# A change to a kernel

A Trainium2 kernel in raw Bass. Each change is traced through the code before it is run; then its result is given, and at the end why.

## The inputs

From the reference program:

~~~python
kernel_name = 'mk_macaron_d1_jaxref_r8_190ac3'
~~~

The reference program's inputs, by name, type and shape:

~~~text
L0_attn_queries: float32 [16, 256, 128]
L0_attn_keys: float32 [1, 512, 128]
L0_attn_values: float32 [1, 512, 128]
L0_attn_Wq_w: float32 [128, 128]
L0_attn_Wq_b: float32 [128]
L0_attn_Wk_w: float32 [128, 128]
L0_attn_Wk_b: float32 [128]
L0_attn_Wv_w: float32 [128, 128]
L0_attn_Wv_b: float32 [128]
L0_ffn_ln_scale: float32 [128]
L0_ffn_ln_bias: float32 [128]
L0_ffn_gate_w: float32 [8, 128]
L0_ffn_Wg: float32 [8, 128, 256]
L0_ffn_Wu: float32 [8, 128, 256]
L0_ffn_Wd: float32 [8, 256, 128]
L0_ffn_sWg: float32 [128, 256]
L0_ffn_sWu: float32 [128, 256]
L0_ffn_sWd: float32 [256, 128]
~~~

## The kernel

This version passes the check below. Parts that the changes do not touch are left out, as marked.

~~~python
from contextlib import ExitStack
import numpy as np
import concourse.bass as bass
from concourse import mybir
F32 = mybir.dt.float32
F32R = mybir.dt.float32r
BF16 = mybir.dt.bfloat16
U32 = mybir.dt.uint32
ALU = mybir.AluOpType
ACT = mybir.ActivationFunctionType
AX = mybir.AxisListType
P = 128
NB, S, H = 16, 256, 128
KEYS, NH, DH = 512, 16, 8
NE, INTER = 8, 256
LN_EPS, TOPK_EPS = 1e-5, 1e-5
GT = 4
GTOK = GT * P
NG = NB * S // GTOK
# ... lines 20 to 22 left out
HI, HJ = 4, 4
MAX_HI, MAX_LO = 24, 25
ROW, ROW_ID, ROW_W = 144, 128, 129
CELL = 128
BLK = 2
PASSES = 4
# ... lines 29 to 34 left out
NOWHERE = 1 << 20
BATCHES = ((0, (0, 1)), (0, (2, 3)), (1, (4, 5)), (1, (6, 7)),
           (2, (0, 1)), (2, (2, 3)), (3, (4,)), (3, (5, 6)), (3, (7,)))
FIRST_OF = tuple(next(n for n, (q, _) in enumerate(BATCHES) if q == p) for p in range(PASSES)) + (len(BATCHES),)
FIRST_BATCHES = FIRST_OF[2]
BT = 2 * GT
NTT = NG * GT
RT = 27
TB = 14
HALVES = 2 * NG
# ... lines 45 to 51 stand in the diff
NUM_MOVES, DEN_MOVES = 16 * 8, 16 * 4
LN_VAR, LN_STEPS = 7, 10
def build(nc, d):
    with ExitStack() as ctx:
        def sb(name, shape, dt=F32):
            return ctx.enter_context(nc.sbuf_tensor(name, shape, dt))
        def sem(name):
            return ctx.enter_context(nc.semaphore(name))
        psum = ctx.enter_context(nc.psum_tensor("psum", [P, 8, 512], F32))
        x = sb("x", [P, NG, GTOK])
# ... lines 62 to 64 left out
        zrow = sb("zrow", [P, 2, NG * GT, ROW])
# ... lines 66 to 73 left out
        stats = sb("stats", [P, NTT, 6])
        ln_tmp = sb("ln_tmp", [P, 4, BT])
        neg_mean, var, var_eps, rstd, shift, rstd2 = (sb(n, [P, NTT]) for n in ("neg_mean", "var", "var_eps", "rstd", "shift", "rstd2"))
        var2 = sb("var2", [P, 3, BT])
        minus_half = sb("minus_half", [P, BT])
        eps = sb("eps", [P, BT])
# ... lines 80 to 84 left out
        ones = sb("ones", [P, P])
        ones_b = sb("ones_b", [P, P], BF16)
        before = sb("before", [P, P], BF16)
        rev = sb("rev", [P, NE])
        base = sb("base", [P, 2, NE])
        lower = sb("lower", [1, NE, NE])
        by_tile = sb("by_tile", [1, 16])
        tile_no = sb("tile_no", [1, NC])
        r_a, r_b, r_c, r_d, r_p = (sb(f"r_{c}", [P, BT, NE]) for c in "abcdp")
        first_e, second_e = sb("first_e", [P, BT, NE]), sb("second_e", [P, BT, NE])
# ... lines 95 to 100 stand in the diff
        t_n, t_nt, t_end, t_pad = (sb(f"t_{n}", [1, NE]) for n in ("n", "nt", "end", "pad"))
        t_cmp = sb("t_cmp", [1, NE, 16])
        t_le = sb("t_le", [1, NE, NE])
        t_ge, t_gx = sb("t_ge", [1, NC, NE]), sb("t_gx", [1, NC, NE])
        t_et, t_st, t_dt, t_ec, t_row = (sb(f"t_{n}", [1, NC]) for n in ("et", "st", "dt", "ec", "row"))
        table = sb("table", [1, 2, 3, NC], U32)
        k_stack = sb("k_stack", [P, HI, KEYS], F32R)
        v_pad = sb("v_pad", [P, KB, HI, HJ, 32])
        wq_hi = sb("wq_hi", [P, HI, P], F32R)
        wq_lo = sb("wq_lo", [P, HI, P], F32R)
# ... lines 111 to 131 left out
        a_neg_mean, a_var_eps, a_rstd, a_shift = (sb(f"a_{n}", [P, GT]) for n in ("neg_mean", "var_eps", "rstd", "shift"))
# ... lines 133 to 147 left out
        def ycomb(g, k):
            return zrow[:, k, g * GT:(g + 1) * GT, 0:H]
        in_g, in_c, in_k, in_pad = sem("in_gates"), sem("in_consts"), sem("in_attention"), sem("in_pad")
        in_x = [sem(f"in_x{g}") for g in range(NG)]
        in_w = [sem(f"in_w{e}") for e in range(NE + 1)]
        gates_scaled, ones_set, pool_set = sem("gates_scaled"), sem("ones_set"), sem("pool_set")
        gates_summed, sums_read = sem("gates_summed"), sem("sums_read")
        k_projected, v_projected = sem("k_projected"), sem("v_projected")
        k_ready, k_step, ident_rounded = sem("k_ready"), sem("k_step"), sem("ident_rounded")
        wq_rounded, wq_split, v_ready, v_padded = sem("wq_rounded"), sem("wq_split"), sem("v_ready"), sem("v_padded")
# ... lines 158 to 164 stand in the diff
        slot_out = [sem(f"slot_out{r}") for r in range(YRING)]
        gu_copied = sem("gate_up_copied")
        gate_ready, up_ready, silu_ready, h_ready = sem("gate_ready"), sem("up_ready"), sem("silu_ready"), sem("h_ready")
        down_done, shared_added, y_scaled = sem("down_done"), sem("shared_added"), sem("y_scaled")
        comb_in, comb_half, combined = [sem(f"comb_in{g}") for g in range(NG)], sem("comb_half"), sem("combined")
        ln_stat, ln_step, ln_done = sem("ln_stat"), sem("ln_step"), sem("ln_done")
        s_filled, s_freed = sem("s_filled"), sem("s_freed")
        m_filled, m_freed = sem("m_filled"), sem("m_freed")
        q_rounded, q_ready = sem("q_rounded"), sem("q_ready")
        y_rounded, y_split, y_added = sem("y_rounded"), sem("y_split"), sem("y_added")
        max_hi, max_lo = sem("max_hi"), sem("max_lo")
        av_done, acc_copied = sem("av_done"), sem("acc_copied")
        num_placed, den_placed = sem("num_placed"), sem("den_placed")
        recip_stored, rden_placed = sem("recip_stored"), sem("rden_placed")
        recip_done, att_done, x_attended = sem("recip_done"), sem("att_done"), sem("x_attended")
        stored = sem("stored")
# ... lines 181 to 188 left out
        def tiles_of(n):
            groups = BATCHES[n][1]
            return slice(groups[0] * GT, (groups[-1] + 1) * GT)
        def phase_of(n):
            return BATCHES[n][0] // 2
        def tiles_before(n):
            return sum(len(groups) * GT for _, groups in BATCHES[:n])
        def moments(ph, groups):
            return [("BM", ph, g, t) for g in groups for t in range(GT)]
        def spread_z(n):
            return [("BZ", n, tau) for tau in range(tiles_of(n).start, tiles_of(n).stop)]
        def turns(n, doubles=True):
            ph, groups = phase_of(n), BATCHES[n][1]
            return [e for g in groups for e in [("ZT", ph, g), ("LG", n, g)]] + ([("BD", ph, g) for g in groups] if doubles else [])
        def scatters(n):
            return [("SC", n, tau) for tau in range(tiles_of(n).start, tiles_of(n).stop)]
        def step(what, last, beside=()):
# ... lines 206 to 211 left out
            return out + list(beside)
        def down(what):
            return [("DN", what)] if what and (what[0] == "T" or what[2] % 2) else []
        def steps(order, beside, last=None):
            out = []
            for what in order:
                out += step(what, last, beside.get(what, ()))
                last = what
            return out
        def first_tiles(ph):
            G = 2 * NT * ph
            return [("WG", G), ("WG", G + 1), ("TU", G), ("TU", G + 1)]
        def halves(ph, k0, k1):
            return [("H", ph, k) for k in range(k0, k1)]
# ... lines 226 to 231 stand in the diff
        def route_of(n, count):
            return [("R", n)] * count
        def tabulate_of(q, count):
            return [("TB", q)] * count
        def with_halves(ph, k, G0, G1, behind):
            out = []
            for G in range(G0, G1):
                out += tiles(G, G + 1)
                if G - G0 in behind:
# ... lines 241 to 245 left out
        for n in range(FIRST_BATCHES):
            first += moments(0, BATCHES[n][1]) + variance_of(n) + [("BR", n), ("BR2", n)] + (spread_z(0) + [("GATES",)] if n == 0 else [])
        def turn_of(n, m):
            return [("ZT", 0, BATCHES[n][1][m])], [("LG", n, BATCHES[n][1][m])]
        (za, la), (zb, lb), z1 = turn_of(0, 0), turn_of(0, 1), spread_z(1)
        first += [("IDS",)] + za + z1[:GT] + la + zb + z1[GT:] + lb + [("BD", 0, g) for g in BATCHES[0][1]] + turn_of(1, 0)[0]
        for n in range(FIRST_BATCHES):
            first += route_of(n, R0) + [("EX", n)]
            if n + 1 < FIRST_BATCHES:
                (_, la), (zb, lb) = turn_of(n + 1, 0), turn_of(n + 1, 1)
                first += la + zb + [("POS", n)] + lb + route_of(n, R1) + [("BD", 0, g) for g in BATCHES[n + 1][1]]
            else:
                first += [("POS", n), ("KEY", 2), ("KEY", 3), ("KEYV",)] + route_of(n, R1)
            first += scatters(0) if n == 0 else [("KEY", 0), ("CNT", 0)] if n == 1 else [("KEY", 1)] if n == 2 else [("CNT", 1)]
            first += spread_z(n + 2) + turn_of(n + 2, 0)[0] if n + 2 < FIRST_BATCHES else []
# ... lines 261 to 264 left out
        first += steps(halves(0, 0, EARLY), {("H", 0, k): split[k - 1:k] + (sc[k - 4:k - 3] if k >= 4 else []) for k in range(1, EARLY)})
# ... lines 266 to 273 left out
        for G, evs in ((NT + 4, [("CB", 0)] + [("MOM", 0, t) for t in range(GT)]), (NT + 5, [("LN", 0)]), (NT + 6, [("CB", 1)]), (NT + 7, [("Z", 0)]),
# ... lines 275 to 277 left out
            beside["T", G] += evs
        first += steps(with_halves(0, EARLY, 0, NT, (1, 4, 7, 10)) + tiles(NT, 2 * NT), beside, ("H", 0, EARLY - 1)) + down(("T", 2 * NT - 1))
# ... lines 280 to 282 left out
        NK = HI * KB * NG
        behind_m = [None] * (4 * NK)
        behind_s = [None] * (2 * NK)
        at_end = [[] for _ in range(NK)]
        def fill(places, at, evs):
            for ev in evs:
                while at < len(places) and places[at] is not None:
                    at += 1
                if at < len(places):
                    places[at] = ev
                else:
                    left_over.append(ev)
                at += 1
            return at
        left_over = []
        for g in range(NG - 1):
            fill(behind_m, 4 * PER_GROUP * g, [("MOM", g + 1, t) for t in range(GT)])
# ... lines 300 to 311 stand in the diff
            at_end[quiet(k + 1)].append(("BR2", n))
            k += 2
            for m, g in enumerate(groups):
                k = fill(behind_s, 2 * k, spread_z(n)[m * GT:(m + 1) * GT]) // 2
                at_end[k].append(("ZT", 1, g))
# ... lines 317 to 323 stand in the diff
            for ev in scatters(n):
                k = quiet(k + 1)
                (at_end[k] if k < NK else late).append(ev)
        k = 0
        for g in range(PG, NG):
            for half in range(2):
                k = quiet(k + 2)
                at_end[k].append(("CP", g, half))
        assert not left_over
        def step_events(k):
# ... lines 334 to 337 left out
            for jp in range(2):
                out = []
                per = len(m) // 4
                for n in (2 * jp, 2 * jp + 1):
                    out += m[per * n:per * n + per] + ([behind_m[4 * k + n]] if behind_m[4 * k + n] else [])
# ... lines 343 to 359 left out
            return out + at_end[k]
# ... lines 361 to 364 left out
        m, n = len(BATCHES) - 2, len(BATCHES) - 1
        second = late + [("BR", m), ("BR2", m)] + spread_z(m)
        r_m, r_n, sc, tb = route_of(m, R1), route_of(n, R1), scatters(m), tabulate_of(3, TB)
        za, la, zb, lb = [[e] for e in turns(m, False)]
        chain = {("H", 1, 1): za, ("H", 1, 2): la + zb, ("H", 1, 3): [("RECIP", NG - 1)] + lb + [("BD", 1, g) for g in BATCHES[m][1]], ("H", 1, 4): route_of(m, 8),
                 ("H", 1, 5): route_of(m, R0 - 8) + [("EX", m)], ("H", 1, 6): [("POS", m)], ("H", 1, 7): [("POST", NG - 1)] + r_m,
                 ("H", 1, 8): moments(1, BATCHES[n][1]) + variance_of(n) + sc[0:1],
                 ("H", 1, 9): [("BR", n), ("BR2", n)] + sc[1:2], ("H", 1, 10): sc[2:4] + first_tiles(1), ("H", 1, 11): spread_z(n) + sc[4:5]}
# ... lines 373 to 375 left out
        for at, evs in ((0, [("ZT", 1, NG - 1)] + sc[5:6]), (1, [("LG", n, NG - 1), ("BD", 1, NG - 1)] + sc[6:7]), (2, route_of(n, 8) + sc[7:8]),
                        (3, route_of(n, R0 - 8) + [("EX", n)]), (4, [("CNT", 3), ("POS", n)] + tb[:5]), (5, tb[5:10]), (6, tb[10:] + r_n[:2]), (7, r_n[2:7]), (8, r_n[7:]),
                        (9, sc_n[0:1]), (10, sc_n[1:2]), (11, sc_n[2:3]), (12, sc_n[3:4])):
            beside["T", 2 * NT + at] += evs
        for g in range(PG):
            beside["T", 3 * NT + 8 + 2 * g] += [("CF", g)]
        second += steps(with_halves(1, 12, 2 * NT, 3 * NT, (9, 15)) + tiles(3 * NT, 4 * NT), beside, ("H", 1, 11)) + down(("T", 4 * NT - 1))
# ... lines 383 to 386 left out
        freed_of = {e: n for n, e in enumerate(e for e in ring_uses if e[0] != "M")}
# ... lines 388 to 395 left out
        step_at, down_at = list(step_of), list(down_of)
        assert len(step_at) == 2 * STEPS and len(down_at) == 2 * (NG + 2 * NT)
        before_tiles = first[:first.index(("GU", ("T", 0)))]
        in_step = [("LG", 1, 3), None, ("LG", 2, 4), ("POS", 1), ("LG", 2, 5), ("LG", 3, 6), ("POS", 2), ("LG", 3, 7), ("KEY", 1), None, ("POS", 3),
                   ("KEY", 3), ("CNT", 1)] + [("GU", what) for what in halves(0, 0, EARLY)]
        paced = {ev: of for ev, of in zip((e for e in before_tiles if e[0] == "SC" and e[2] > 1), in_step) if of}
        half = None
        for ev in second[:second.index(("GU", ("T", 2 * NT)))]:
# ... lines 404 to 430 left out
        def _(sp):
# ... lines 432 to 434 left out
            def load(to, of, done):
                sp.dma_start(to, d[of]).then_inc(done, 16)
# ... lines 437 to 464 left out
            def pad(q):
                sp.wait_ge(tab_step, (q + 1) * TB)
# ... lines 467 to 469 left out
            def load_tiles(q, n0, n1):
                for n in range(n0, n1):
                    G = q * NT + n
                    if n == 0:
                        sp.wait_ge(padded[q], NE * 16)
                        sp.wait_ge(in_pad, 32)
                        sp.wait_ge(dispatched[q], LANDED)
# ... lines 477 to 494 left out
            def place(g):
                if g:
                    sp.wait_ge(x_attended, g)
                for n, of in ((0, acc_a), (1, acc_b)):
                    sp.wait_ge(acc_copied, 2 * g + (n + 1))
                    for i in range(2):
                        to = (2 * n + i) * HJ * DH
                        sp.dma_start(den_c[to:to + HJ * DH, :],
                                     of[half + DH * i:P:2 * half, :]).then_inc(den_placed, 16)
                    for j in range(HJ):
                        sp.dma_start(num[32 * j + n * half:32 * j + (n + 1) * half, :],
                                     of[32 * j:32 * j + half, :]).then_inc(num_placed, 16)
# ... lines 507 to 509 left out
                for j in range(HJ):
                    sp.dma_start(rden[32 * j:32 * j + 32, :],
                                 d["recip"][:, j, :].unsqueeze(1).broadcast_to([HI, DH, GTOK])).then_inc(rden_placed, 16)
# ... lines 513 to 543 left out
        def _(pe):
# ... lines 545 to 556 left out
            def claim(ev):
                if use_of[ev] >= 2:
# ... lines 559 to 561 left out
                    else:
                        pe.wait_ge(s_freed, freed_of[last] + 1)
# ... lines 564 to 570 left out
            def logits(n, g):
                ph = phase_of(n)
                pe.wait_ge(s_freed, freed_of["ZT", ph, g] + 1)
# ... lines 574 to 577 left out
            def positions(n):
                bt = len(BATCHES[n][1]) * GT
                if n == 0:
                    pe.wait_ge(in_c, IN_C)
                pe.wait_ge(rt_step, n * RT + 15)
# ... lines 583 to 592 left out
            def count(q):
                n = FIRST_OF[q + 1]
                pe.wait_ge(rt_step, (n - 1) * RT + 15)
# ... lines 596 to 612 left out
            def gate_up(what):
                k = step_of[what]
                if what[0] == "H":
                    _, ph, half = what
                    g, i = divmod(half, 2)
                    if half == 0:
# ... lines 619 to 622 left out
                        else:
                            pe.wait_ge(m_freed, len(max_of))
                            pe.wait_ge(s_freed, freed_of["S", NK - 1, 1] + 1)
                    if i == 0:
                        pe.wait_ge(s_freed, freed_of["ZT", ph, g] + 1)
                else:
                    G = what[1]
                    pe.wait_ge(s_freed, freed_of["TU", G] + 1)
# ... lines 631 to 683 left out
            def run(order):
                for ev in order:
                    kind = ev[0]
                    if kind == "S":
                        _, k, jp = ev
                        u, kb = divmod(k, KB)
                        if kb == 0 and jp == 0:
                            pe.wait_ge(s_freed, freed_of["MT", u] + 1)
# ... lines 692 to 741 left out
                    elif kind == "AV":
# ... lines 743 to 745 left out
                        pe.wait_ge(s_freed, freed_of["S", k, 1] + 1)
# ... lines 747 to 777 left out
        def _(act):
            def normalise(n, tau):
                groups = BATCHES[n][1]
                if tau == tiles_of(n).start:
                    act.wait_ge(shift_done, n + 1)
                    if phase_of(n):
                        act.wait_ge(dispatched[BATCHES[n][0] - 2], LANDED)
# ... lines 785 to 789 left out
            def double_z(ph, g):
                act.wait_ge(z_done, ph * NG + g + 1)
                nc.scalar.copy(zrow[:, 1, g * GT:(g + 1) * GT, 0:H], zrow[:, 0, g * GT:(g + 1) * GT, 0:H]).then_inc(z_doubled, 1)
            def exps(n):
                bt = len(BATCHES[n][1]) * GT
                act.wait_ge(rt_step, n * RT + 4)
                nc.scalar.activation(r_p[:, 0:bt], r_d[:, 0:bt], ACT.Exp).then_inc(exp_done, 1)
                act.wait_ge(rt_step, n * RT + 9)
                nc.scalar.activation(r_e2[:, 0:bt], r_2[:, 0:bt], ACT.Exp).then_inc(exp_done, 1)
# ... lines 799 to 805 left out
            def pad_values():
                act.wait_ge(v_ready, 1)
                act.wait_ge(pool_set, POOL_SETS)
# ... lines 809 to 818 left out
            def scale_y(what):
# ... lines 820 to 823 left out
                for b in range(BLK):
                    last = nc.scalar.activation(yrow[:, G % YRING, b, :], psum[:, Y_BANK[n % 2], b * H:(b + 1) * H], ACT.Copy,
                                                scale=slots_of(G)[:, b, ROW_W:ROW_W + 1])
                last.then_inc(y_scaled, 1)
            def run(order):
                for ev in order:
# ... lines 830 to 833 left out
                    if kind == "S":
# ... lines 835 to 840 left out
                        nc.scalar.activation(probs[:, k % PRING, 2 * jp:2 * jp + 2, :], psum[:, b:b + 2, :], ACT.Exp,
                                             scale=float(DH) ** -0.5).then_inc(s_freed, 1)
                    elif kind == "PROJ":
# ... lines 844 to 848 left out
                        nc.scalar.activation(q_first[:, u % 2, :], bank(b), ACT.Relu, bias=bq_first[:, i:i + 1],
                                             scale=first_row).then_inc(s_freed, 1)
                    elif kind == "YT":
                        act.wait_ge(y_split, ev[1])
                        nc.scalar.copy(a_zT[:], bank(b)).then_inc(s_freed, 1)
                    elif kind == "MT":
                        u = ev[1]
                        if u >= 2:
                            act.wait_ge(s_freed, freed_of["S", KB * (u - 2) + KB - 1, 1] + 1)
                        nc.scalar.copy(q_full[:, u % 2, :], bank(b)).then_inc(s_freed, 1)
# ... lines 859 to 871 left out
                    elif kind == "ZT":
# ... lines 873 to 875 left out
                        nc.scalar.copy(zT_of(ph, g), bank(b)).then_inc(s_freed, 1)
                    elif kind == "LG":
                        _, n, g = ev
                        if n:
                            act.wait_ge(rt_step, (n - 1) * RT + 1)
                        at = (g - BATCHES[n][1][0]) * GT * NE
                        nc.scalar.copy(logits_sb[:, at:at + GT * NE], psum[:, b, 0:GT * NE]).then_inc(s_freed, 1)
                    elif kind == "POS":
                        n = ev[1]
                        if n:
                            act.wait_ge(rt_step, (n - 1) * RT + 22)
                        cols = len(BATCHES[n][1]) * GT * NE
                        nc.scalar.copy(pos_sb[:, 0:cols], psum[:, b, 0:cols]).then_inc(s_freed, 1)
                    elif kind == "CNT":
                        if ev[1]:
                            act.wait_ge(tab_step, TB)
                        nc.scalar.copy(t_n[:], psum[0:1, b, 0:NE]).then_inc(s_freed, 1)
# ... lines 893 to 898 left out
                    elif kind == "TU":
# ... lines 900 to 902 left out
                        nc.scalar.copy(zslot_T[:, G % 2, :], psum[:, b, 0:BLK * CELL]).then_inc(s_freed, 1)
# ... lines 904 to 915 left out
        def _(dve):
            tt, ts = nc.vector.tensor_tensor, nc.vector.tensor_scalar
            stt, cp = nc.vector.scalar_tensor_tensor, nc.vector.tensor_copy
            reduce = nc.vector.tensor_reduce
            def spread(v, n):
                return v.unsqueeze(2).broadcast_to([*v.shape, n])
            nc.vector.memset(ones[:], 1.0).then_inc(ones_set, 1)
            def moments(ph, g, t):
                if t == 0:
                    if ph == 0:
                        dve.wait_ge(in_x[g], 16)
                    else:
                        dve.wait_ge(x_attended, g + 1)
                nc.vector.bn_stats(stats[:, g * GT + t, :], token_tile(x, g * GT + t)).then_inc(stat_done, 1)
            def variance(n):
                T = tiles_of(n)
                bt = T.stop - T.start
# ... lines 933 to 938 stand in the diff
                yield
                tt(m2, m2_e, m2_o, ALU.add).then_inc(var_step, 1)
                yield
                dve.wait_ge(var_step, n * LN_VAR + 3)
                ts(neg_mean[:, T], total, -0.5, None, ALU.mult).then_inc(var_step, 1)
                yield
                stt(out=apart2, in0=apart, scalar=0.25, in1=apart, op0=ALU.mult, op1=ALU.mult).then_inc(var_step, 1)
                yield
                dve.wait_ge(var_step, n * LN_VAR + 5)
                stt(out=var[:, T], in0=m2, scalar=1.0 / H, in1=apart2, op0=ALU.mult, op1=ALU.add).then_inc(var_step, 1)
                yield
                dve.wait_ge(var_step, n * LN_VAR + 6)
                ts(var_eps[:, T], var[:, T], LN_EPS, None, ALU.add).then_inc(var_step, 1)
                yield
            variances = [variance(n) for n in range(len(BATCHES))]
            def scale_gates():
                dve.wait_ge(in_g, IN_G)
                ts(gate_s[:, 0, :], gate_t[:], ln_scale[:], None, ALU.mult).then_inc(gates_scaled, 1)
                ts(gate_s[:, 1, :], gate_t[:], ln_bias[:], None, ALU.mult).then_inc(gates_scaled, 1)
                dve.wait_ge(gates_summed, 1)
                cp(gate_sum[:].rearrange("p a e -> p (a e)"), psum[:, GS_BANK, 0:2 * NE]).then_inc(sums_read, 1)
            def route(n):
                T = tiles_of(n)
                bt = T.stop - T.start
                rev_t = rev[:].unsqueeze(1).broadcast_to([P, bt, NE])
                a, b, c, dd = r_a[:, 0:bt], r_b[:, 0:bt], r_c[:, 0:bt], r_d[:, 0:bt]
                e1, e2 = first_e[:, 0:bt], second_e[:, 0:bt]
                v1, v2 = r_1[:, 0:bt], r_2[:, 0:bt]
                def done(ins):
                    ins.then_inc(rt_step, 1)
                def after(step):
# ... lines 970 to 975 stand in the diff
                done(tt(a, logits_sb[:, 0:bt * NE].rearrange("p (t e) -> p t e", e=NE), spread(rstd2[:, T], NE), ALU.mult))
                yield
                after(1)
                done(tt(b, a, gate_sum[:, 1, :].unsqueeze(1).broadcast_to([P, bt, NE]), ALU.add))
                yield
                after(2)
                done(reduce(v1, b, AX.X, ALU.max))
                yield
                after(3)
                done(tt(dd, b, spread(v1, NE), ALU.subtract))
                yield
                after(4)
                done(stt(out=a, in0=dd, scalar=0.0, in1=rev_t, op0=ALU.is_equal, op1=ALU.mult))
                yield
                after(5)
                done(reduce(v1, a, AX.X, ALU.max))
                yield
                after(6)
                done(tt(e1, rev_t, spread(v1, NE), ALU.is_equal))
                yield
                after(7)
                done(stt(out=b, in0=e1, scalar=-1e30, in1=dd, op0=ALU.mult, op1=ALU.add))
                yield
                after(8)
                done(reduce(v2, b, AX.X, ALU.max))
                yield
                after(9)
                done(tt(a, b, spread(v2, NE), ALU.is_equal))
                yield
                after(10)
                done(tt(c, a, rev_t, ALU.mult))
                yield
                after(11)
                done(reduce(v1, c, AX.X, ALU.max))
                yield
                after(12)
                done(tt(e2, rev_t, spread(v1, NE), ALU.is_equal))
                yield
                after(13)
                done(tt(chosen[:, 0:bt], e1, e2, ALU.add))
                yield
                after(14)
                with nc.allow_low_precision("counts up to 12 are exact"):
                    done(reduce(chosen_sum[:, BATCHES[n][0] % 2, n - FIRST_OF[BATCHES[n][0]], :], chosen[:, 0:bt].rearrange("p t e -> p e t"), AX.X, ALU.add))
                yield
                dve.wait_ge(exp_done, 2 * n + 2)
                done(reduce(r_sum[:, 0:bt], r_p[:, 0:bt], AX.X, ALU.add))
                yield
                after(16)
                done(stt(out=r_3[:, 0:bt], in0=r_sum[:, 0:bt], scalar=TOPK_EPS, in1=r_e2[:, 0:bt], op0=ALU.mult, op1=ALU.add))
                yield
                after(17)
                done(ts(r_4[:, 0:bt], r_3[:, 0:bt], 1.0, None, ALU.add))
                yield
                after(18)
                done(nc.vector.reciprocal(r_5[:, 0:bt], r_4[:, 0:bt]))
                yield
                after(19)
                if phase_of(n):
                    dve.wait_ge(dispatched[BATCHES[n][0] - 2], LANDED)
                done(ts(zrow[:, 0, T, ROW_W], r_5[:, 0:bt], 0.5, None, ALU.mult))
                yield
                after(20)
                done(tt(zrow[:, 1, T, ROW_W], zrow[:, 0, T, ROW_W], r_e2[:, 0:bt], ALU.mult))
                yield
                dve.wait_ge(s_freed, freed_of["POS", n] + 1)
                done(tt(a, pos_sb[:, 0:bt * NE].rearrange("p (t e) -> p t e", e=NE),
                        base[:, BATCHES[n][0] % 2, :].unsqueeze(1).broadcast_to([P, bt, NE]), ALU.add))
                yield
                after(22)
                done(tt(b, e1, a, ALU.mult))
                yield
                after(23)
                done(reduce(slot_f[:, 0, 0:bt], b, AX.X, ALU.add))
                yield
                done(tt(c, e2, a, ALU.mult))
                yield
                after(25)
                done(reduce(slot_f[:, 1, 0:bt], c, AX.X, ALU.add))
                yield
                after(26)
                done(cp(slot[:, :, T], slot_f[:, :, 0:bt]))
                yield
            routes = [route(n) for n in range(len(BATCHES))]
            def tabulate(q):
                def done(ins):
                    ins.then_inc(tab_step, 1)
                def after(step):
                    dve.wait_ge(tab_step, q * TB + step)
                dve.wait_ge(s_freed, freed_of["CNT", q] + 1)
                done(tt(t_cmp[:], spread(t_n[:], 16), by_tile[:].unsqueeze(1).broadcast_to([1, NE, 16]), ALU.is_gt))
                yield
                after(1)
                done(reduce(t_nt[:], t_cmp[:], AX.X, ALU.add))
                yield
                after(2)
                done(tt(t_le[:], t_nt[:].unsqueeze(1).broadcast_to([1, NE, NE]), lower[:], ALU.mult))
                yield
                after(3)
                done(reduce(t_end[:], t_le[:], AX.X, ALU.add))
                yield
                after(4)
                ends = t_end[:].unsqueeze(1).broadcast_to([1, NC, NE])
                done(tt(t_ge[:], ends, spread(tile_no[:], NE), ALU.is_le))
                yield
                after(5)
# ... lines 1082 to 1104 left out
            def split_keys(n):
                if n == 0:
                    dve.wait_ge(k_ready, 2 * HI)
                    dve.wait_ge(in_k, IN_K)
                    tt(k_fp, k_fp, k_stack[:].bitcast(F32), ALU.subtract).then_inc(k_step, 1)
                elif n == 1:
                    dve.wait_ge(k_step, 1)
                    ts(k_fp, k_fp, k_lo_part, None, ALU.mult).then_inc(k_step, 1)
                else:
                    dve.wait_ge(k_step, 2)
                    stt(out=k_stack[:], in0=k_stack[:].bitcast(F32), scalar=k_hi_part, in1=k_fp, op0=ALU.mult, op1=ALU.add).then_inc(k_step, 1)
            def add_value_bias():
                dve.wait_ge(in_k, IN_K)
                dve.wait_ge(v_projected, 1)
                tt(v_fp, bank(G_BANK[0]).rearrange("p (k c) -> p k c", k=KB), bv[:].unsqueeze(1).broadcast_to([P, KB, H]),
                   ALU.add).then_inc(v_ready, 1)
            def split_wq(n):
                if n == 0:
                    cp(wq_hi[:], wq_raw).then_inc(wq_rounded, 1)
                else:
                    dve.wait_ge(wq_rounded, 1)
                    tt(wq_lo[:], wq_raw, wq_hi[:].bitcast(F32), ALU.subtract).then_inc(wq_split, 1)
            def product(what):
# ... lines 1128 to 1132 left out
                tt(h[:, k % 2, :], silu[:, k % 2, :], bank(U_BANK[k % 2]), ALU.mult).then_inc(h_ready, 1)
            def add_shared(what):
                g, n = what[2] // 2, down_of[what]
                dve.wait_ge(down_done, n + 1)
                stt(out=x[:, g, :], in0=bank(Y_BANK[n % 2]), scalar=0.5, in1=x[:, g, :], op0=ALU.mult, op1=ALU.add).then_inc(shared_added, 1)
# ... lines 1138 to 1140 left out
            def copy_gate_up(G):
# ... lines 1142 to 1144 left out
                if G % NT == 0:
                    dve.wait_ge(tab_step, (G // NT + 1) * TB)
# ... lines 1147 to 1150 left out
                for b in range(BLK):
                    cp(w_gu[:, G % 2, b, :].unsqueeze(1), w[:, bass.ds(expert(G, b), 1), 0:2 * INTER]).then_inc(gu_copied, 1)
            def combine(ph, g):
# ... lines 1154 to 1156 left out
                tt(xg, xg, ycomb(g, 0), ALU.add).then_inc(comb_half, 1)
                dve.wait_ge(comb_half, ph * NG + g + 1)
                tt(xg, xg, ycomb(g, 1), ALU.add).then_inc(combined, 1)
            def run(order):
                for ev in order:
# ... lines 1162 to 1186 left out
                    elif kind == "BV":
                        next(variances[ev[1]])
                    elif kind == "R":
                        next(routes[ev[1]])
                    elif kind == "TB":
                        next(tables[ev[1]])
# ... lines 1193 to 1205 left out
                        product(ev[1])
                    elif kind == "DN" and ev[1][0] == "H":
                        add_shared(ev[1])
                    elif kind == "WG":
                        copy_gate_up(ev[1])
            run(first)
            run(attention)
            run(second)
        @block.gpsimd
# ... lines 1215 to 1230 stand in the diff
                pool.wait_ge(var_step, (n + 1) * LN_VAR)
                nc.gpsimd.tensor_tensor(rstd[:, T], var_eps[:, T], halves, ALU.pow).then_inc(rstd_done, 1)
                pool.wait_ge(rstd_done, n + 1)
                nc.gpsimd.tensor_tensor(shift[:, T], neg_mean[:, T], rstd[:, T], ALU.mult).then_inc(shift_done, 1)
            def deviations2(n):
                T = tiles_of(n)
                scaled, squared, with_eps = (var2[:, c, 0:T.stop - T.start] for c in range(3))
                halves = minus_half[:, 0:T.stop - T.start]
                nc.gpsimd.tensor_tensor(scaled, var[:, T], rstd[:, T], ALU.mult).then_inc(var2_step, 1)
                pool.wait_ge(var2_step, n * 3 + 1)
                nc.gpsimd.tensor_tensor(squared, scaled, rstd[:, T], ALU.mult).then_inc(var2_step, 1)
                pool.wait_ge(var2_step, n * 3 + 2)
                nc.gpsimd.tensor_tensor(with_eps, squared, eps[:, 0:T.stop - T.start], ALU.add).then_inc(var2_step, 1)
                pool.wait_ge(var2_step, n * 3 + 3)
                nc.gpsimd.tensor_tensor(rstd2[:, T], with_eps, halves, ALU.pow).then_inc(rstd2_done, 1)
            def scatter(n, tau):
                if tau == tiles_of(n).start:
                    pool.wait_ge(rt_step, (n + 1) * RT)
                q, ph = BATCHES[n][0], phase_of(n)
                if tau % GT == 0:
                    pool.wait_ge(z_doubled, ph * NG + tau // GT + 1)
                step = paced.get(("SC", n, tau))
                if step and step[0] == "KEY":
                    pool.wait_ge(k_ready, 2 * step[1] + 2)
                elif step and step[0] == "GU":
                    pool.wait_ge(silu_ready, step_of[step[1]] + 1)
                elif step:
                    pool.wait_ge(s_freed, freed_of[step] + 1)
                for k in range(2):
                    nc.gpsimd.indirect_dma_start(d["zd"], bass.IndirectOffsetOnAxis(ap=slot[:, k, tau:tau + 1], axis=0),
                                                 zrow[:, k, tau, :], None).then_inc(dispatched[q], 16)
# ... lines 1262 to 1267 left out
            def combine(g, k):
                xg = x[:, g, :].rearrange("p (t f) -> p t f", t=GT)
                if k == 0:
# ... lines 1271 to 1273 left out
                    nc.gpsimd.tensor_tensor(xg, xg, ycomb(g, 0), ALU.add).then_inc(comb_half, 1)
                else:
                    pool.wait_ge(comb_half, g + 1)
                    nc.gpsimd.tensor_tensor(xg, xg, ycomb(g, 1), ALU.add).then_inc(combined, 1)
            def normalise(g):
                mean_e, mean_o, m2_e, m2_o = (a_stats[:, :, c] for c in (1, 4, 2, 5))
                total, apart, m2, apart2, half_gap = (a_tmp[:, c, :] for c in range(5))
                tt = nc.gpsimd.tensor_tensor
                def done(ins):
                    ins.then_inc(ln_step, 1)
                def after(step):
                    pool.wait_ge(ln_step, g * LN_STEPS + step)
                pool.wait_ge(ln_stat, (g + 1) * GT)
                done(tt(total, mean_e, mean_o, ALU.add))
                done(tt(apart, mean_e, mean_o, ALU.subtract))
                done(tt(m2, m2_e, m2_o, ALU.add))
                after(3)
                done(nc.gpsimd.tensor_scalar(a_neg_mean[:], total, -0.5, None, ALU.mult))
                done(tt(apart2, apart, apart, ALU.mult))
                done(nc.gpsimd.tensor_scalar(m2, m2, 1.0 / H, LN_EPS, ALU.mult, ALU.add))
                after(5)
                done(nc.gpsimd.tensor_scalar(half_gap, apart2, 0.25, None, ALU.mult))
                after(7)
                done(tt(a_var_eps[:], half_gap, m2, ALU.add))
                after(8)
                done(tt(a_rstd[:], a_var_eps[:], minus_half[:, 0:GT], ALU.pow))
                after(9)
                done(tt(a_shift[:], a_neg_mean[:], a_rstd[:], ALU.mult))
# ... lines 1302 to 1308 stand in the diff
                    elif kind == "IDS":
                        pool.wait_ge(in_c, IN_C)
                        nc.gpsimd.tensor_copy(zrow[:, :, :, ROW_ID].bitcast(U32), row_ids[:]).then_inc(ids_placed, 1)
                        pool.wait_ge(ids_placed, 1)
                    elif kind == "SC":
                        scatter(ev[1], ev[2])
                    elif kind == "DN" and ev[1][0] == "T":
                        results_out(ev[1][1])
                    elif kind == "CP":
                        combine(ev[1], ev[2])
# ... lines 1319 to 1322 left out
                    elif kind == "Z":
# ... lines 1324 to 1327 left out
                        for t in range(GT):
                            last = nc.gpsimd.tensor_scalar(a_z[:, t, :], x[:, g, t * H:(t + 1) * H], a_rstd[:, t:t + 1], a_shift[:, t:t + 1],
                                                           ALU.mult, ALU.add)
                        last.then_inc(ln_done, 1)
                    elif kind == "PROJ":
                        u = ev[1]
                        pool.wait_ge(s_freed, freed_of[ev] + 1)
                        if u >= 2:
                            pool.wait_ge(s_filled, use_of["MT", u - 2] + 1)
                        nc.gpsimd.tensor_tensor(q_parts[:, u % 2, :], q_first[:, u % 2, :], q_round[:, u % 2, :].bitcast(F32),
                                                ALU.subtract).then_inc(q_ready, 1)
                    elif kind == "YT":
                        g = ev[1]
                        pool.wait_ge(s_freed, freed_of[ev] + 1)
                        nc.gpsimd.tensor_copy(yT_hi, a_zT[:]).then_inc(y_rounded, 1)
                        pool.wait_ge(y_rounded, g + 1)
                        nc.gpsimd.tensor_tensor(yT_lo, a_zT[:], yT_hi.bitcast(F32), ALU.subtract).then_inc(y_split, 1)
                        nc.gpsimd.tensor_tensor(x[:, g, :], x[:, g, :], a_z[:].rearrange("p t f -> p (t f)"), ALU.add).then_inc(y_added, 1)
                    elif kind == "M" and last_of_unit(ev):
# ... lines 1347 to 1353 left out
                        nc.gpsimd.tensor_tensor(lo, neg_max[:, u % 2], hi.bitcast(F32), ALU.subtract).then_inc(max_lo, 1)
            def post(g):
                pool.wait_ge(rden_placed, g * (16 * HJ) + 16 * HJ)
                pool.wait_ge(num_placed, g * NUM_MOVES + NUM_MOVES)
                nc.gpsimd.tensor_tensor(num, num, rden, ALU.mult).then_inc(att_done, 1)
                pool.wait_ge(att_done, g + 1)
                pool.wait_ge(y_added, g + 1)
                for t in range(2):
                    xs = x[:, g, :].rearrange("p (b k t) -> p b k t", b=2, t=2)[:, :, :, t]
                    last = nc.gpsimd.tensor_tensor(xs, xs, num.rearrange("p (b t k) -> p b t k", b=2, t=2)[:, :, t, :], ALU.add)
# ... lines 1364 to 1368 left out
def kernel(L0_attn_queries, L0_attn_keys, L0_attn_values, L0_attn_Wq_w, L0_attn_Wq_b, L0_attn_Wk_w, L0_attn_Wk_b,
# ... lines 1370 to 1372 left out
    from concourse.bass_utils import run_bass_kernel_spmd
# ... lines 1374 to 1429 left out
~~~

## The check

Each version is built for the chip and then run in the instruction-level simulator with its race detector on. The run must end, and the outputs must be finite and agree with the reference within bounds. A version can fail by a data race, a semaphore race, a deadlock, NaN or inf, wrong values, a read of memory that it has not written, or a refusal by the build. The simulator fills memory that was never written with NaN and refuses most reads of bytes that still belong to an earlier tile.

## Change 1, to the kernel above

~~~diff
--- before.py
+++ after.py
@@ -45,7 +45,7 @@
 STEPS = HALVES + 2 * NT
 RING_KINDS = ("S", "PROJ", "YT", "MT", "ZT", "LG", "POS", "CNT", "TU")
 IN_G, IN_C, IN_K = 4 * 16, 9 * 16, 8 * 16
-POOL_SETS = 7
+POOL_SETS = 8
 LANDED = 2 * PG * GT * 16
 ZRING, YRING = 8, 4
 PRING = 3
@@ -95,6 +95,8 @@
         r_1, r_2, r_e2, r_sum, r_3, r_4, r_5 = (sb(f"r_{n}", [P, BT]) for n in range(7))
         chosen = sb("chosen", [P, BT, NE], BF16)
         chosen_sum = sb("chosen_sum", [P, 2, 3, NE], BF16)
+        h_4, h_2 = sb("h_4", [P, BT, NE // 2]), sb("h_2", [P, BT, NE // 4])
+        minus_one = sb("minus_one", [P, BT])
         slot_f = sb("slot_f", [P, 2, BT])
         slot = sb("slot", [P, 2, NTT], U32)
         logits_sb, pos_sb = sb("logits", [P, BT * NE]), sb("positions", [P, BT * NE])
@@ -158,7 +160,7 @@
         stat_done, var_step, rstd_done, shift_done = sem("stat_done"), sem("var_step"), sem("rstd_done"), sem("shift_done")
         var2_step, rstd2_done = sem("var2_step"), sem("rstd2_done")
         z_done, z_doubled = sem("z_done"), sem("z_doubled")
-        rt_step, exp_done, tab_step = sem("rt_step"), sem("exp_done"), sem("tab_step")
+        rt_step, rt_half, var_half, exp_done, tab_step = sem("rt_step"), sem("rt_half"), sem("var_half"), sem("exp_done"), sem("tab_step")
         ids_placed = sem("ids_placed")
         dispatched, padded = [sem(f"dispatched{q}") for q in range(PASSES)], [sem(f"padded{q}") for q in range(PASSES)]
         slot_in = [sem(f"slot_in{r}") for r in range(ZRING)]
@@ -226,6 +228,8 @@
         def tiles(G0, G1):
             return [("T", G) for G in range(G0, G1)]
         R0, R1 = 15, 12
+        RP1, LN_VAR_POOL = 19, 8
+        POOL_BATCHES = tuple(range(FIRST_BATCHES, FIRST_OF[3]))
         NU = HI * NG
         def variance_of(n):
             return [("BV", n)] * LN_VAR
@@ -300,12 +304,23 @@
         posted = {g: PER_GROUP * (g + 1) + AT["POST"] for g in range(NG)}
         def quiet(k):
             return k + {0: 1, 1: 0, 2: 0, 3: 2}[k % KB]
+        def lay(k, evs, per):
+            evs = list(evs)
+            while evs:
+                count = per if quiet(k) == k else per // 2
+                at_end[k] += evs[:count]
+                del evs[:count]
+                k += 1
+            return k - 1
         late = []
         for n in range(FIRST_BATCHES, len(BATCHES) - 1):
             groups = BATCHES[n][1]
             for g in groups:
                 k = fill(behind_m, 4 * (posted[g] + 5), moments(1, [g])) // 4
-            k = quiet(fill(behind_m, 4 * k, variance_of(n)) // 4 + 1)
+            if n in POOL_BATCHES:
+                k = quiet(lay(quiet(k + 1), [("VP", n)] * LN_VAR_POOL, 5) + 1)
+            else:
+                k = quiet(fill(behind_m, 4 * k, variance_of(n)) // 4 + 1)
             if n == len(BATCHES) - 2:
                 break
             at_end[k].append(("BR", n))
@@ -317,7 +332,10 @@
                 at_end[k + 1] += [("BD", 1, g), ("LG", n, g)]
             k = fill(behind_m, 4 * (k + 3), route_of(n, R0)) // 4 + 1
             at_end[k] += [("EX", n), ("POS", n)]
-            k = fill(behind_m, 4 * (k + 2), route_of(n, R1)) // 4
+            if n in POOL_BATCHES:
+                k = lay(k + 2, [("RP", n)] * RP1, 3)
+            else:
+                k = fill(behind_m, 4 * (k + 2), route_of(n, R1)) // 4
             if n + 1 == FIRST_OF[3]:
                 at_end[k].append(("CNT", 2))
                 fill(behind_m, 4 * (k + 1), tabulate_of(2, TB))
@@ -933,6 +951,8 @@
                 mean_e, mean_o, m2_e, m2_o = (stats[:, T, c] for c in (1, 4, 2, 5))
                 total, apart, apart2, m2 = (ln_tmp[:, c, 0:bt] for c in range(4))
                 dve.wait_ge(stat_done, tiles_before(n + 1))
+                if n - 1 in POOL_BATCHES:
+                    dve.wait_ge(var_step, n * LN_VAR)
                 tt(total, mean_e, mean_o, ALU.add).then_inc(var_step, 1)
                 yield
                 tt(apart, mean_e, mean_o, ALU.subtract).then_inc(var_step, 1)
@@ -970,6 +990,8 @@
                     dve.wait_ge(rt_step, n * RT + step)
                 dve.wait_ge(s_freed, freed_of["LG", n, BATCHES[n][1][-1]] + 1)
                 dve.wait_ge(rstd2_done, n + 1)
+                if n - 1 in POOL_BATCHES:
+                    dve.wait_ge(rt_step, n * RT)
                 if n == 0:
                     dve.wait_ge(in_c, IN_C)
                     dve.wait_ge(sums_read, 1)
@@ -1215,16 +1237,112 @@
         def _(pool):
             nc.gpsimd.memset(minus_half[:], -0.5).then_inc(pool_set, 1)
             nc.gpsimd.memset(eps[:], LN_EPS).then_inc(pool_set, 1)
+            nc.gpsimd.memset(minus_one[:], -1.0).then_inc(pool_set, 1)
             nc.gpsimd.memset(zrow[:, :, :, ROW_W + 1:], 0.0).then_inc(pool_set, 1)
-            pool.wait_ge(pool_set, 3)
+            pool.wait_ge(pool_set, 4)
             def set_up():
                 nc.gpsimd.memset(max_stage[:].bitcast(F32), 0.0).then_inc(pool_set, 1)
                 nc.gpsimd.memset(v_pad[:], 0.0).then_inc(pool_set, 1)
-                pool.wait_ge(pool_set, 5)
+                pool.wait_ge(pool_set, 6)
                 for i in range(2):
                     c = 2 * DH + DH * i
                     nc.gpsimd.memset(v_pad[:, :, i:HI:2, :, c:c + DH], 1.0).then_inc(pool_set, 1)
                 pool.wait_ge(pool_set, POOL_SETS)
+            tt, ts = nc.gpsimd.tensor_tensor, nc.gpsimd.tensor_scalar
+            def variance(n):
+                T = tiles_of(n)
+                bt = T.stop - T.start
+                mean_e, mean_o, m2_e, m2_o = (stats[:, T, c] for c in (1, 4, 2, 5))
+                total, apart, apart2, m2 = (ln_tmp[:, c, 0:bt] for c in range(4))
+                pool.wait_ge(stat_done, tiles_before(n + 1))
+                pool.wait_ge(var_step, n * LN_VAR)
+                tt(total, mean_e, mean_o, ALU.add).then_inc(var_step, 1)
+                yield
+                tt(apart, mean_e, mean_o, ALU.subtract).then_inc(var_step, 1)
+                yield
+                tt(m2, m2_e, m2_o, ALU.add).then_inc(var_step, 1)
+                yield
+                pool.wait_ge(var_step, n * LN_VAR + 3)
+                ts(neg_mean[:, T], total, -0.5, None, ALU.mult).then_inc(var_step, 1)
+                yield
+                tt(apart2, apart, apart, ALU.mult).then_inc(var_step, 1)
+                yield
+                ts(m2, m2, 1.0 / H, LN_EPS, ALU.mult, ALU.add).then_inc(var_step, 1)
+                yield
+                pool.wait_ge(var_step, n * LN_VAR + 6)
+                ts(apart2, apart2, 0.25, None, ALU.mult).then_inc(var_half, 1)
+                pool.wait_ge(var_half, 2 * (n - FIRST_BATCHES) + 1)
+                yield
+                tt(var_eps[:, T], apart2, m2, ALU.add).then_inc(var_half, 1)
+                pool.wait_ge(var_half, 2 * (n - FIRST_BATCHES) + 2)
+                ts(var[:, T], var_eps[:, T], -LN_EPS, None, ALU.add).then_inc(var_step, 1)
+                yield
+            def route(n):
+                T = tiles_of(n)
+                bt = T.stop - T.start
+                a, b, c = r_a[:, 0:bt], r_b[:, 0:bt], r_c[:, 0:bt]
+                e1, e2 = first_e[:, 0:bt], second_e[:, 0:bt]
+                x4, x2 = h_4[:, 0:bt], h_2[:, 0:bt]
+                halves_done = (n - FIRST_BATCHES) * 7
+                def done(ins):
+                    ins.then_inc(rt_step, 1)
+                def after(step):
+                    pool.wait_ge(rt_step, n * RT + step)
+                def part(ins):
+                    nonlocal halves_done
+                    halves_done += 1
+                    ins.then_inc(rt_half, 1)
+                def after_part():
+                    pool.wait_ge(rt_half, halves_done)
+                def folded(to, of):
+                    part(tt(x4, of[:, :, 0:4], of[:, :, 4:8], ALU.add))
+                    yield
+                    after_part()
+                    part(tt(x2, x4[:, :, 0:2], x4[:, :, 2:4], ALU.add))
+                    yield
+                    after_part()
+                    done(tt(to, x2[:, :, 0], x2[:, :, 1], ALU.add))
+                    yield
+                pool.wait_ge(rt_step, n * RT + 15)
+                pool.wait_ge(exp_done, 2 * n + 2)
+                yield from folded(r_sum[:, 0:bt], r_p[:, 0:bt])
+                after(16)
+                part(ts(r_3[:, 0:bt], r_sum[:, 0:bt], TOPK_EPS, None, ALU.mult))
+                yield
+                after_part()
+                done(tt(r_3[:, 0:bt], r_3[:, 0:bt], r_e2[:, 0:bt], ALU.add))
+                yield
+                after(17)
+                done(ts(r_4[:, 0:bt], r_3[:, 0:bt], 1.0, None, ALU.add))
+                yield
+                after(18)
+                pool.wait_ge(dispatched[BATCHES[n][0] - 2], LANDED)
+                done(tt(r_5[:, 0:bt], r_4[:, 0:bt], minus_one[:, 0:bt], ALU.pow))
+                yield
+                after(19)
+                done(ts(zrow[:, 0, T, ROW_W], r_5[:, 0:bt], 0.5, None, ALU.mult))
+                yield
+                after(20)
+                done(tt(zrow[:, 1, T, ROW_W], zrow[:, 0, T, ROW_W], r_e2[:, 0:bt], ALU.mult))
+                yield
+                pool.wait_ge(s_freed, freed_of["POS", n] + 1)
+                done(tt(a, pos_sb[:, 0:bt * NE].rearrange("p (t e) -> p t e", e=NE),
+                        base[:, BATCHES[n][0] % 2, :].unsqueeze(1).broadcast_to([P, bt, NE]), ALU.add))
+                yield
+                after(22)
+                done(tt(b, e1, a, ALU.mult))
+                yield
+                after(23)
+                yield from folded(slot_f[:, 0, 0:bt], b)
+                done(tt(c, e2, a, ALU.mult))
+                yield
+                after(25)
+                yield from folded(slot_f[:, 1, 0:bt], c)
+                after(26)
+                done(nc.gpsimd.tensor_copy(slot[:, :, T], slot_f[:, :, 0:bt]))
+                yield
+            routes = {n: route(n) for n in POOL_BATCHES}
+            variances = {n: variance(n) for n in POOL_BATCHES}
             def deviations(n):
                 T = tiles_of(n)
                 halves = minus_half[:, 0:T.stop - T.start]
@@ -1302,7 +1420,11 @@
             def run(order):
                 for ev in order:
                     kind = ev[0]
-                    if kind == "BR":
+                    if kind == "RP":
+                        next(routes[ev[1]])
+                    elif kind == "VP":
+                        next(variances[ev[1]])
+                    elif kind == "BR":
                         deviations(ev[1])
                     elif kind == "BR2":
                         deviations2(ev[1])
~~~

### Trace

1. Hunks in order.
 - `POOL_SETS` goes from 7 to 8.
 - New SBUF: `h_4`, `h_2`, `minus_one` (128 + 64 + 32 bytes per partition, small).
 - New semaphores `rt_half`, `var_half`.
 - New constants `RP1 = 19`, `LN_VAR_POOL = 8`, `POOL_BATCHES`.
 - Schedule: new `lay`; the variance and the last 12 routing steps of pool batches become `VP` and `RP` events in `at_end`.
 - DVE `variance` and `route` get a wait when batch n-1 is a pool batch.
 - Pool gets a `minus_one` memset, changed set counts, and generators `variance` and `route`, which touch `ln_tmp`, `var`, `var_eps`, `neg_mean`, `r_*`, `zrow`, `slot_f`, `slot`.
 - Pool `run` dispatches `RP` and `VP`.

2. Constants. `BATCHES` gives `FIRST_OF` = (0, 2, 4, 6, 9), so `FIRST_BATCHES` = 4 and `POOL_BATCHES` = (4, 5). Both have bt = 8. Batch 6 is one group, (4,).

3. Does the memset count reach 8? `minus_half`, `eps`, `minus_one`, `zrow` make 4, matching `wait_ge(pool_set, 4)`. `max_stage` and `v_pad` make 6, and the loop of two makes 8. It closes on `POOL_SETS = 8`.

4. Pool `route` counts. `done` calls: sum 16, r_3 17, r_4 18, r_5 19, zrow 20 and 21, a 22, b 23, slot_f 24, c 25, slot_f 26, slot 27. That is RT. Yields: 3 + 2 + 1 + 1 + 1 + 1 + 1 + 1 + 3 + 1 + 3 + 1 = 19 = RP1. Parts: 2 + 1 + 2 + 2 = 7, matching `(n - FIRST_BATCHES) * 7`.

5. Could the folds overwrite `x4` or `x2` too early? Each `x4` read is awaited by `after_part()` before the last add. The first fold's `x2` read is awaited by `after(16)`, the second's by `after(25)`, which needs increment 24 too. Closed. `r_p` is rewritten by ACT only after `n * RT + 4` of the next batch, which follows all 27 steps of the pool batch. `logits_sb` and `pos_sb` are protected by the ACT waits on +1 and +22.

6. Pool `variance`: six `var_step` increments, two on `var_half`, and the seventh `var_step` with `var`. That is LN_VAR = 7, in 8 yields. In-place `m2` follows the wait for 3; in-place `apart2` follows the wait for 6. `var_half` bases 0 and 2 are right. The operands are SBUF tensors and `pow` is already used on Pool in `deviations`; no PSUM operand appears. Closed.

7. Can `rt_step` or `var_step` be met by the wrong engine's increments? Pool starts only at `n * RT + 15`; DVE starts batch n+1 only after `dve.wait_ge(rt_step, n * RT)` with its own n. For n = 6 that is 162, all 27 steps of batch 5. Ownership passes cleanly, but DVE now blocks in order on Pool. So the question is whether Pool's last `("RP", 5)` can be reached while DVE stands at the first `("R", 6)`.

8. Place batch 5 in the attention schedule. KB = 512/128 = 4, taken as the block count that `quiet` indexes with keys 0 to 3, so NK = 4·4·8 = 128 and `PER_GROUP` is taken as 16 steps. `AT["POST"]` is left out; call it p. `posted[3]` = 64 + p, so the last moments fill step 69 + p and k = 70 + p. First p ≡ 0 mod 4, with all steps below relative to p:
 - `quiet(71)` = 73. VP: 5 at 73, 3 at 74; lay returns 74; `quiet(75)` = 77.
 - BR at 77, k = 79. `spread_z` takes two steps per group, so ZT at 81 and 83, LG at 84.
 - R0 = 15 fills from 86, returning k = 90 with EX and POS there.
 - `lay(92, ..., 3)` puts 1 at 92, 3 at 93, 3 at 94, 1 at 95, 1, 3, 3, 1 at 96 to 99, 1 at 100, and the last 2 at 101.

9. Place batch 6 for the same p. `posted[4] + 5` = 85; k = 86 after moments. Seven BV give 87 + 1 = 88; `quiet(88)` = 89. k = 91, `spread_z` of one group gives 93, LG at 94, and `route_of(6, R0)` fills from 4·(93 + 3), step 96. The ("MOM", 7, t) slots at 96 could push this to 97 for p = 0. DVE's first R of batch 6 therefore stands at 96 or 97, while the last RP of batch 5 stands at the end of 101. In the old schedule batch 5's R1 = 12 filled 92 to 94, finished before it.

10. Other residues of p:
 - p ≡ 1: RP starts at 91 and ends at 100; R6 starts at 95.
 - p ≡ 2: RP starts at 90 and ends at 99; R6 starts at 95.
 - p ≡ 3: VP spills to 73, `quiet(74) = 74`, RP starts at 89 and ends at 98; `quiet(88) = 90`, so R6 starts at 97, or later if the ("MOM", 7, t) slots push it.
 In every case R6 is earlier in the event order than the last RP.

11. Is this only a stall? Both engines walk the one `attention` list in order. DVE's stopped R is in `behind_m`, between M events, so DVE issues no later M until Pool passes the last RP. Pool, on its way there, meets `elif kind == "M" and last_of_unit(ev):`, which reads `neg_max[:, u % 2]` for that unit. The score maxima come out of PSUM, which GpSimd cannot touch (the Trainium skill, PSUM page), and the DVE owns the M work. A unit is KB = 4 steps, so a stretch of four or more steps normally holds one unit's last M. For p ≡ 0, 1, 2 the stretch is about 96 to 101, 95 to 100 and 95 to 99, enough to hold one. For p ≡ 3 the stretch is short (97 to 98 at most), and whether an M end lies in it depends on lines left out; `quiet` shows Pool busy at residues 3 and 0, and 97 + p has residue 0.

12. Follow it: DVE waits for `rt_step` >= 162. Only Pool's remaining RP raise it. Pool waits for the maximum of a unit whose last M sits behind DVE's wait. Vector instructions run in queue order, so nothing passes the wait. Neither advances.

13. Remaining places. Batch 4 to 5: batch 4 is laid 32 steps earlier than batch 5, so R5 comes long after the last RP of batch 4. BV of batch 6 at 86 follows VP of 5 at 73 and 74. Scatters of 5 follow `lay`'s returned k, so their `(n + 1) * RT` wait is behind the RP on the same queue. PE `count` needs only +15. No fault there.

14. Weighing: counts, buffers and hand-overs agree. The one fault is an ordering cycle between DVE's wait for 162 and Pool's M work ahead of its last RP. It arises for three residues of the unprinted offset on every schedule, and possibly for the fourth. The forecast is a deadlock in the second half of the attention phase; the doubt rests on the hidden `AT` and the order within `step_events`.

Verdict before the run: it deadlocks (chance of passing: 24 in 100).

### Result

The version deadlocked.

~~~text
DeadlockException: Deadlock detected!
simulate(): machine quiescent with 17 timeline(s) still parked — deadlock:
  Core 0: DVE waits for PL, PL waits for DVE.
  Core 0: DVE is stuck at I-17046 (TensorTensor, kernel.py:998): rt_step (Sem143) is 160 a
~~~

## Trying a fix

Steps 8 to 12 found this. DVE's TensorTensor holds at the start of routing batch 6, which needs 162; rt_step is 160, so batch 5's 26th and 27th increments are missing. "DVE waits for PL, PL waits for DVE" is step 12's cycle; the message breaks off before the awaited value.

~~~diff
--- before.py
+++ after.py
@@ -314,4 +314,5 @@
             return k - 1
         late = []
+        laid = 0
         for n in range(FIRST_BATCHES, len(BATCHES) - 1):
             groups = BATCHES[n][1]
@@ -331,8 +332,8 @@
                 at_end[k].append(("ZT", 1, g))
                 at_end[k + 1] += [("BD", 1, g), ("LG", n, g)]
-            k = fill(behind_m, 4 * (k + 3), route_of(n, R0)) // 4 + 1
+            k = fill(behind_m, 4 * max(k + 3, laid + 1), route_of(n, R0)) // 4 + 1
             at_end[k] += [("EX", n), ("POS", n)]
             if n in POOL_BATCHES:
-                k = lay(k + 2, [("RP", n)] * RP1, 3)
+                k = laid = lay(k + 2, [("RP", n)] * RP1, 3)
             else:
                 k = fill(behind_m, 4 * (k + 2), route_of(n, R1)) // 4
~~~

Each batch's first R now lies at least one step after the previous batch's last RP, so no later M sits behind the wait for 162. Batch 5 keeps its place. Batch 6 starts a few steps later, behind the pass 2 table; by the trace's assumed offsets it still fits in 128 steps. The risks are a full behind_m tripping the left_over assertion, scatters moved into late, and a second fault in the new Pool generators that the deadlock hid. Chance of passing: 72 in 100.

The patched version passed the check.

The run confirms that batch 6's first `R` belongs behind batch 5's last `RP`; the patched version was not run on a chip. The patch cures the order; batch 6 gives up its earlier slots and now follows pass 2's table. "no later M sits behind the wait" is false: later M do, just none before that `RP`. Step 12's M is a guess at left-out lines. Batch 6's `BV` has a semaphore wait of the same kind on batch 5's `VP`; that the `BV` lies behind the `VP` in the list rests on spacing alone, since the patch puts no lower bound on it.

## Why change 1 failed

The printed order and the message decide it together: both engines walk one list in order, and batch 6's first `R` stood before batch 5's last `RP`. Nothing that DVE does behind its wait may be needed by Pool before Pool has raised the awaited count, and the message reports that Pool was waiting for DVE. Before the change DVE did both halves of a batch itself and had no such wait. A chip would stop too (not run): the Trainium skill, in its page on debugging hangs, lists unsatisfiable semaphore waits as a cause.

The trace in hindsight. Steps 9 to 12 decided it, with the right pair and the right wait.

Step 9, "Seven BV give 87 + 1 = 88", is false: slots 344 to 358 hold batch 5's `R0`, so BV takes 359 to 365, giving 92, LG at 98 and `R` at 100, not "96 or 97". Its "filled 92 to 94" is false too: with `BV` in `behind_m`, the old schedule had batch 5's `R0` from step 82 and its `R1` at 88 to 90, still before batch 6's `R`. Step 10: "R6 starts at 95" is 99 for p ≡ 1 and 98 for p ≡ 2, and for p ≡ 3, where "`quiet(88) = 90`" should be `quiet(90) = 90`, 97 stands, each unless the ("MOM", 7, t) slots push `BV`, and with it `R`, a step later, as they do in this kernel. Step 11: "96 to 101, 95 to 100 and 95 to 99" should be, without that push, 100 to 101, 99 to 100, 98 to 99. Each is two steps from residue 0, about as short as for p ≡ 3, so "enough to hold one" does not follow, and step 14's split into three residues and a fourth has no ground. Step 13: "BV of batch 6 at 86" is 89 for p ≡ 0. Step 10's conclusion, that `R6` comes before the last `RP` in every case, holds with the corrected numbers.

Steps 11 and 12 rest on left-out M lines. The result settles that Pool waits for DVE, not for which instruction; the patched version's pass bears out the order of the two events.

To carry over. When part of one engine's work moves to another and a cross-engine wait is added, compare the last moved event with the first event behind the wait in the shared order. If the wait comes first, nothing that the waiting engine does behind it may be needed by the other engine before that engine has raised the count. Lay out the schedule with slots that earlier batches already hold.
